# A change to a kernel

A Trainium2 kernel in raw Bass. Each change is traced through the code before it is run; then its result is given, and at the end why.

## The inputs

The reference program's inputs, by name, type and shape:

~~~text
x: float32 [16, 64, 256]
ctx_1024: float32 [16, 1601, 256]
L0_xattn_Wq: float32 [256, 256]
L0_xattn_bq: float32 [256]
L0_xattn_Wk: float32 [256, 256]
L0_xattn_bk: float32 [256]
L0_xattn_Wv: float32 [256, 256]
L0_xattn_bv: float32 [256]
L0_xattn_Wo: float32 [256, 256]
L0_xattn_bo: float32 [256]
L0_xattn_w1: float32 [64, 3]
L0_xattn_b1: float32 [64]
L0_xattn_w2: float32 [64, 64]
L0_xattn_b2: float32 [64]
L0_xattn_w3: float32 [1, 64]
L0_xattn_b3: float32 [1]
L0_attn_ln_g: float32 [256]
L0_attn_ln_b: float32 [256]
L0_attn_mix_w: float32 [256, 1, 3]
L0_attn_mix_b: float32 [256]
L0_attn_Wi: float32 [256, 256]
L0_attn_bi: float32 [256]
L0_attn_Wsin: float32 [256, 64]
L0_attn_bsin: float32 [64]
L0_attn_Wd: float32 [256, 64]
L0_attn_bd: float32 [64]
L0_attn_Wsel: float32 [256, 64]
L0_attn_bsel: float32 [64]
L0_attn_Wso: float32 [64, 256]
L0_attn_bso: float32 [256]
L0_attn_Wg: float32 [256, 256]
L0_attn_bg: float32 [256]
L0_attn_Wout: float32 [256, 256]
L0_attn_bout: float32 [256]
L0_ffn_w_gate: float32 [704, 256]
L0_ffn_w_up: float32 [704, 256]
L0_ffn_w_down: float32 [256, 704]
~~~

## The kernel

This version passes the check below. Parts that the changes do not touch are left out, as marked.

~~~python
from contextlib import ExitStack
import concourse.bass as bass
from concourse import mybir
ALU = mybir.AluOpType
ACT = mybir.ActivationFunctionType
AX = mybir.AxisListType
F32 = mybir.dt.float32
F32R = mybir.dt.float32r
I32 = mybir.dt.int32
P = 128
B = 16
SQ = 64
D = 256
DB = D // P
NTOK = B * SQ
TILES = NTOK // P
H = 16
HD = D // H
SK = 1601
NPAIR = H // 2
PPB = NPAIR // DB
QT4 = H // 4
RT = P // PPB
CH = [(0, 400), (400, 400), (800, 400), (1200, 401)]
NCH = len(CH)
CW = max(w for _, w in CH)
KTILES = (SK + P - 1) // P
KLAST = SK - (KTILES - 1) * P
KEVEN = KLAST + KLAST % 2
GW = 4 * P
S1U = NCH * NPAIR
VU = (KTILES + 1) // 2
S2U = VU * PPB
DH = 64
SD = 64
FF = 704
FT = (FF + P - 1) // P
FLAST = FF - (FT - 1) * P
FC = FF // 2
QB = 16
EPS = 1e-5
NPR = 5
VR = D + D // 2
NKF = 2
LOG_T_MAX = 2.302585092994046
LOG_T_MIN = -LOG_T_MAX
STEPS = S1U
HALF = P // 2
def before(u):
    return (u - 3, 0) if u >= 3 else ((S1U - 3, S1U - 2, S1U - 1)[(u + 1) % 3], 1)
def unit1(u):
    return u // NPAIR, S1_P[u]
PJ_PLAN = [(1, ("k", 4, 0)), (5, ("v", 4, 0)), (7, ("k", 5, 0)), (9, ("v", 5, 0)), (11, ("k", 6, 0)),
           (12, ("v", 6, 0)), (13, ("m",)), (17, ("k", 0, 1)), (19, ("v", 0, 1)), (21, ("k", 1, 1)), (23, ("v", 1, 1)),
           (25, ("k", 2, 1)), (27, ("v", 2, 1)), (29, ("k", 3, 1)), (31, ("v", 3, 1))]
N_M = sum(w[0] == "m" for _, w in PJ_PLAN)
N_OLD = sum(w[0] != "m" and w[-1] == 0 for _, w in PJ_PLAN)
N_NEW = len(PJ_PLAN) - N_M - N_OLD
CTX_AT = {1: (5, 0), 9: (6, 0), 11: (0, 1), 15: (1, 1), 20: (2, 1), 24: (3, 1), 28: (4, 1)}
UNTIL = [(lo + w - 1) // (2 * P) for lo, w in CH]
S2_IDLE = (36, 37)
S2_AT = [s for s in range(14, 14 + S2U + 2) if s not in S2_IDLE]
S1_P = [0, 1, 2, 3, 6, 7, 4, 5, 2, 3, 0, 1, 4, 5, 6, 7] + 2 * list(range(NPAIR))
STATS_AT = [1, 3, 8, 10]
MLP_AT = {5: 0, 6: 1, 7: 2}
N_MLP = len(MLP_AT)
W_AT, GELU_AT, C_AT = 2, 5, 9
FIN_AT = [14, 15]
QUERIES_AT = 22
COL = {}
for _n, _w in [("bq", 2), ("bk", 2), ("bv", 2), ("b1", 1), ("b2", 1), ("b3", 1), ("ln_g", 2), ("ln_b", 2),
               ("mix_w", 6), ("mix_b", 2), ("bi", 2), ("bsin", 1), ("bd", 1), ("bsel", 1), ("bso", 2), ("bg", 2)]:
    COL[_n] = sum(w for _, w in COL.values()), _w
NCOL = sum(w for _, w in COL.values())
NCST = 4
QN, QN_HEAD = 10, 6
WQ_CALLS = 6
WT_USES = 9
TL_USES = 15
NCONST, NLATE = 5 + 2 + 16, 8
SC_DIFF, SC_SUMS, SC_VAR, SC_CLIP, SC_N = 2, 7, 15, 16, 22
FIN_PV, FIN_RCP, FIN_N = 4, 6, 8
SETUP_KV = 6 * DB
SETUP_HALVES = SETUP_KV + 4
SETUP_MV = SETUP_LN = SETUP_HALVES + 2 * TILES
SETUP_ALL = SETUP_LN + TILES + DB + 3 + 3
WQ_SLOT = {0: {6: 0, 12: 1, 18: 2, 24: 3}, 1: {10: 4, 16: 5}}
W_SLOT = {1: {12: 0, 14: 1, 16: 2, 18: 3, 21: 4, 24: 5}, 2: {12: 6, 14: 7, 16: 8}}
T_AT = {"wo": 20, "h_t": 26, "state": 29, "u": 31, "g": 33, "y": 42, "out": 44, "x_t": 51, "gate0": 53, "up0": 55,
        "gate1": 57, "up1": 60, "h_t0": 75, "h_t1": 77, "down": 78}
LN_AT = [22, 24, 46]
X1_AT, Z_AT = 25, 43
QUANT_AT = {LN_AT[2] + 1: (0, range(0, 4), range(0, 5)), LN_AT[2] + 2: (0, range(5, 7), range(5, 10)),
            T_AT["up1"] + 2: (1, range(0, 2), range(0, 2)), T_AT["up1"] + 3: (1, range(2, 4), range(2, 5)),
            68: (1, range(5, 7), range(5, 10))}
QUANT_POOL_AT = {LN_AT[2] + 1: (0, range(4, 5)), LN_AT[2] + 2: (0, range(7, 10)), T_AT["up1"] + 3: (1, range(4, 5)),
                 68: (1, range(7, 10))}
TD_STEPS = ["x1a", "bn2", "ag2", "xin", "bn3", "ag3", "h0", "c1g0", "c1g1", "c2g0", "c2g1", "c3g0", "c3g1", "dec",
            "dec2", "drive", "selh", "zero", "scan", "ss", "gg", "y0", "y1", "x2a", "bn4", "ag4", "xn4", "gate0", "up0",
            "gate1", "up1", "outs"]
TD = {n: i for i, n in enumerate(TD_STEPS)}
TD_N = len(TD_STEPS)
TA_STEPS = ["ht0", "ht1", "xst", "dec", "sel", "u0", "u1", "g0", "g1", "xq", "th0", "th1", "hq0", "hq1"]
TA = {n: i for i, n in enumerate(TA_STEPS)}
TA_N = len(TA_STEPS)
TG_STEPS = ["xt", "var2", "rstd2", "var3", "rstd3", "x1", "base", "zm", "zt", "var4", "rstd4"]
TG = {n: i for i, n in enumerate(TG_STEPS)}
TG_N = len(TG_STEPS)
class Slot:
    def __init__(self, it, r, b=None, back=0):
        self.it, self.r, self.b, self.back = it, r, b, back
        self.first = 1 if b is None else 0
        self.par = r % 2
        self.tail = b is None or 3 <= b <= B + 2
        self.last = None
        if back == 0 and r == 1 and (b is None or 5 <= b <= B + 3):
            self.last = Slot(it, r, b, 1)
    def lin(self, k, c=0):
        return self.it * (2 * k) + (2 * k * self.first + k * self.r + c)
    def tile(self, k, c=0):
        return self.it * k + (c - k + k * self.first - k * self.back)
    def prev(self):
        if self.b is None:
            return Slot(self.it, self.r - 1)
        return Slot((self.b - 2) // 2, 1 + (self.b - 2) % 2, self.b - 1)
    def unit(self, step, lag):
        return (self, step - lag) if step >= lag else (self.prev(), STEPS + step - lag)
    def second(self, step, lag):
        at, s = (step - lag, self)
        if at < S2_AT[0]:
            at, s = STEPS + at, self.prev()
        return s, (S2_AT.index(at) if at in S2_AT else S2U)
    def td(self, name):
        return self.tile(TD_N, 1 if name is None else TD[name] + 2)
    def ta(self, name):
        return self.tile(TA_N, TA[name] + 1)
    def tg(self, name):
        return self.tile(TG_N, TG[name] + 1)
    def quant_alone(self):
        return self.b is not None and self.b >= B + 2
    def tl(self, use):
        return self.tile(TL_USES, use + 1)
    def qc(self, call):
        return self.tile(2 * QN, QN * (WQ_CALLS + call + 1))
    def q32(self, off):
        return self.it * 128 + 128 * ((self.r + off) // 2 + 1 + self.first)
    def context_at(self, step):
        return step in CTX_AT and self.has(*((-1, B - 2) if CTX_AT[step][1] else (0, B - 1)))
    def place(self, w, off):
        return (self.par + off + w) % NKF
    def has(self, lo, hi):
        return self.b is None or lo <= self.b <= hi
    def pj(self, n):
        if self.b is None:
            return self.lin(N_M + N_OLD + N_NEW, N_NEW + N_OLD + N_NEW - (N_M + N_OLD + N_NEW) + n)
        full = N_M + N_OLD + N_NEW
        if self.b == -1:
            return n
        if self.b == 0:
            return N_NEW + n
        if self.b <= B - 1:
            return N_NEW + N_OLD + N_NEW + full * (self.b - 1) + n
        return N_NEW + N_OLD + N_NEW + full * (B - 2) + N_M + N_OLD + n
    def after(self, what):
        return next(use + 1 for _, use, w in self.plan() if w == what)
    def plan(self):
        got = []
        for step, what in PJ_PLAN:
            if what[0] == "m":
                ok = self.has(1, B)
            elif what[-1] == 0:
                ok = self.has(0, B - 1)
            else:
                ok = self.has(-1, B - 2)
            if ok:
                got.append((step, self.pj(len(got)), what))
        return got
def need(eng, sem, value):
    if isinstance(value, int) and value <= 0:
        return
    eng.wait_ge(sem, value)
def run(eng, slot):
    for b in (-1, 0, 1, 2, 3, 4):
        slot(Slot((b - 1) // 2, 1 + (b - 1) % 2, b))
    with eng.bass.Fori(1, B // 2 - 2, engines=(eng.engine,), hint_back_edge=True) as it:
        slot(Slot(it, 1))
        slot(Slot(it, 2))
    for b in range(B - 1, B + 4):
        slot(Slot((b - 1) // 2, 1 + (b - 1) % 2, b))
def build(nc, t, q_dram, out):
    ctx = ExitStack()
    with ctx:
        def sb(name, shape, dt=F32):
            return ctx.enter_context(nc.sbuf_tensor(name, shape, dt))
        def ps(name):
            return ctx.enter_context(nc.psum_tensor(name, [P, 512], F32))
        def sem(name):
            return ctx.enter_context(nc.semaphore(name))
        ident = sb("ident", [P, P])
        blockmask = sb("blockmask", [P, 4])
        cst = sb("cst", [P, NCST])
        cols = sb("cols", [P, NCOL])
        bvs = sb("bvs", [P, DB, DB])
        bvp = sb("bvp", [P, DB])
        hmask = sb("hmask", [P, DB, H])
        halves = sb("halves", [P, 8])
        wo = sb("wo", [P, DB, D])
        wkv = sb("wkv", [P, 2, 2, DB, D], F32R)
        w1m = sb("w1m", [P, 3, DH])
        fm = sb("fm", [P, 3, 2, NPAIR])
        w2s = sb("w2s", [DH, P])
        w3b = sb("w3b", [DH, P])
        wi, wg2, wout = (sb(n, [P, DB, D]) for n in ("wi", "wg2", "wout"))
        wst = sb("wst", [P, 3, DB, SD])
        wso = sb("wso", [SD, D])
        late = sb("late", [P, 2 * FT * D + DB * FF])
        gate_raw, up_raw = (late[:, FT * D * i:FT * D * (i + 1)].rearrange("p (a b) -> p a b", b=D) for i in range(2))
        qt = late[:, 0:DB * NTOK].rearrange("p (a b) -> p a b", b=NTOK)
        down_raw = late[:, 2 * FT * D:2 * FT * D + DB * FF].rearrange("p (a b) -> p a b", b=FF)
        gate_t, up_t = (sb(n, [P, DB, FF]) for n in ("gate_t", "up_t"))
        down_t = sb("down_t", [P, FT, D])
        stage = sb("stage", [P, VU, DB, 2 * P])
        cr = sb("cr", [P, NKF, 2, DB, 2 * P], F32R)
        kt = [sb(f"kt{i}", [P, DB, SK + 2]) for i in range(2)]
        vt = [sb(f"vt{i}", [P, KTILES * VR]) for i in range(2)]
        xs = xn = vt[1][:, 0:TILES * D].rearrange("p (a b) -> p a b", b=D)
        xnt = kt[1][:, :, 0:NTOK]
        def vblocks(i):
            return vt[i][:, :].rearrange("p (k n) -> p k n", n=3 * HD)
        def vhead(i, k, m, g, r, j):
            at = VR * k + 3 * HD * (4 * g + 2 * (r // 2) + j) + HD * (r % 2)
            return vt[i][0:m, at:at + 2 * HD]
        qbd = [sb(f"qbd{i}", [P, DB, P]) for i in range(2)]
        q2bd = [sb(f"q2bd{i}", [P, DB, P]) for i in range(2)]
        sx = sb("sx", [P, DB, P])
        shrow = sb("shrow", [P, DB, P], F32R)
        ones_r = sb("ones_r", [P, P], F32R)
        ering = sb("ering", [P, 3, CW])
        pring = sb("pring", [P, NPR, GW])
        wk, wv = (pring[:, i, :].rearrange("p (a b) -> p a b", b=D) for i in range(2))
        wq = pring[:, 2, :].rearrange("p (a b) -> p a b", b=D)
        w1b = pring[:, 3, 0:3 * DH].rearrange("p (a b) -> p a b", b=DH)
        idle = sb("idle", [P, 1])
        ksum = sb("ksum", [P, DB, 2 * P + 1])
        negm = [sb(f"negm{i}", [P, NPAIR, NCH]) for i in range(2)]
        est = sb("est", [P, NPAIR, NCH, 6])
        feat = [sb(f"feat{i}", [P, 4, NPAIR]) for i in range(2)]
        st = sb("st", [P, 3, NPAIR, NCH])
        es = sb("es", [P, 2, NPAIR, NCH, 2])
        r8 = sb("r8", [P, 5, NPAIR])
        hm = sb("hm", [P, DB, H])
        hid = sb("hid", [DH, 2, H])
        lt = sb("lt", [P, 3, H])
        ccol = sb("ccol", [P, DB])
        fin = sb("fin", [P, 3, DB, SQ])
        attnt = sb("attnt", [P, DB, P])
        bns = sb("bns", [P, 8, 6])
        mv = sb("mv", [P, 8, 2])
        rstd = sb("rstd", [P, 8])
        powh = sb("powh", [P, 8])
        epst = sb("epst", [P, 8])
        taken = [0]
        def part(n):
            taken[0] += n
            return late[:, taken[0] - n:taken[0]]
# ... lines 266 to 311 left out
        def col(name, k=0, n=P):
            return cols[0:n, COL[name][0] + k:COL[name][0] + k + 1]
# ... lines 314 to 318 left out
            def wide(x):
                return x.unsqueeze(2).to_broadcast([P, nb, QB])
# ... lines 321 to 345 left out
        def blocks16(v):
            return v.rearrange("p (a b) -> p a b", b=QB)
        def hidden_rows(call):
            v = (xn4, hb)[call]
            return blocks16(v[:, :]), v.shape[1] // QB
        def weight_rows(call):
            if call < 4:
                v = (gate_raw, up_raw)[call // 2][:, 3 * (call % 2):3 * (call % 2) + 3, :].rearrange("p a b -> p (a b)")
            else:
                v = down_raw[:, call - 4, :]
            return blocks16(v), v.shape[1] // QB, QN * call
        block = ctx.enter_context(nc.Block())
        def bank_of(s, what):
            return tlp if s.b == -1 and what[0] == "v" else pjp
        def span(start, size):
            return slice(start, start + size) if isinstance(start, int) else bass.ds(start, size)
        @block.sync
        def _(sp):
            def rowblocks(name):
                return t[name].rearrange("(c p) n -> p c n", p=P)
            def load_context(w, batch):
                lo = 2 * P * w
                n = min(2 * P, SK - lo)
                sp.dma_start(stage[:, w, :, 0:n], t["ctx"][batch, :, lo:lo + n]
                             .rearrange("a (c p) k -> p (a c) k", p=P)).then_inc(ctx_in[w], 16)
# ... lines 371 to 398 left out
            def load_queries(par, start):
                src = q_dram[:, span(start, SQ)].rearrange("(g r d) n -> r d g n", g=DB, d=HD)
                for r in range(2 * PPB):
                    i = r % 2
                    sp.dma_start(qbd[par][HD * r:HD * r + HD, :, SQ * i:SQ * i + SQ], src[r, :, :, :]
                                 ).then_inc(q_in[par], 16)
            sp.wait_ge(q_zero, 1)
            load_queries(0, 0)
            def slot(s):
                if s.tail and s.r == 1:
# ... lines 409 to 411 left out
                    sp.dma_start(xt[:, :], t["x"][span(s.tile(P), P), :]).then_inc(xt_in, 16)
# ... lines 413 to 421 left out
                if s.last:
                    need(sp, td, s.last.td("outs"))
                    sp.dma_start(out[span(s.last.tile(P), P), :], outs[:, :]).then_inc(out_done, 16)
# ... lines 425 to 437 left out
        def _(pe):
# ... lines 439 to 508 left out
            def scores(s, u):
# ... lines 510 to 512 left out
                if u == 0:
                    need(pe, q_in[s.par], s.q32(0))
                if u == (NCH - 1) * NPAIR:
                    need(pe, ks_ready, s.lin(1, 1))
                was, back = before(u)
# ... lines 518 to 522 left out
            def unit2(v):
                k = 2 * (v // PPB)
                return k, (S1_P[S2_AT[v] % STEPS] + 2) % PPB, [min(P, SK - P * (k + i)) for i in range(min(2, KTILES - k))]
            def scores2(s, units):
                for v in units:
# ... lines 528 to 589 left out
                def blocks(w, rhs):
                    for g in range(DB):
                        for d in range(DB):
                            last = nc.tensor.matmul(tlp[:, P * g:P * g + P], w[:, d, P * g:P * g + P], rhs[:, d, :],
                                                    start=(d == 0), stop=(d == DB - 1))
                    return last
# ... lines 596 to 742 left out
            def gelu(s, n):
                need(act, mlp_full, s.lin(N_MLP, n + 1 - N_MLP))
                nc.scalar.activation(hid[:, n, :], tlp[0:DH, 0:H], ACT.Gelu,
                                     bias=col("b1" if n == 0 else "b2", 0, DH)).then_inc(mlp_free, 1)
            def split_context(s, w, off):
                need(act, ctx_in[w], s.lin(16, 16 * off + 16))
                if w < NKF:
                    need(act, pj_full, s.after(("v", VU + w - NKF, 0)) if s.has(0, B) else 0)
                elif ("v", w - NKF, off) in [what for _, _, what in s.plan()]:
                    need(act, pj_full, s.after(("v", w - NKF, off)))
                else:
                    need(act, pj_full, s.prev().after(("v", w - NKF, 1)))
                n = 2 * P if w < VU - 1 else KEVEN
                nc.scalar.activation(cr[:, s.place(w, off), 0, :, 0:n], stage[:, w, :, 0:n],
                                     ACT.Identity).then_inc(ctx_hi, 1)
            def exp1(s, u):
                c, p = unit1(u)
                w = CH[c][1]
                need(act, s1_max, s.lin(S1U, u + 1))
                was, back = before(u)
                need(act, s1_sum, s.lin(S1U, was + 1 - S1U * back))
                nc.scalar.activation(ering[:, u % 3, 0:w], s1p[u % 3][:, 0:w], ACT.Exp,
                                     bias=negm[s.par][:, p, c:c + 1]).then_inc(s1_exp, 1)
            def exp2(s, v):
                k = v // PPB
                m, n = (P, GW) if k < VU - 1 else (KLAST, GW // 2)
                need(act, s2_full, s.lin(S2U, v + 1 - S2U))
                last = v - NPR if v >= NPR else S2U - 1 - (S2U - 1 - v) % NPR - S2U
                need(act, pv_done, s.lin(S2U, last + 1 - S2U))
                nc.scalar.activation(pring[0:m, v % NPR, 0:n], s2p[v % 2][0:m, 0:n], ACT.Exp).then_inc(s2_exp, 1)
# ... lines 773 to 863 left out
        def _(pool):
# ... lines 865 to 871 left out
            def divide(s):
                need(pool, fin_c, s.lin(FIN_N, FIN_RCP - 2 * FIN_N))
                nc.gpsimd.tensor_tensor(fin[:, 1, :, :], fin[:, 1, :, :], fin[:, 2, :, :], ALU.mult).then_inc(fin_c, 1)
                need(pool, fin_c, s.lin(FIN_N, FIN_RCP + 1 - 2 * FIN_N))
                bv = bvp[:, :].unsqueeze(2).to_broadcast([P, DB, SQ])
                nc.gpsimd.tensor_tensor(attnt[:, :, SQ * s.par:SQ * s.par + SQ], fin[:, 1, :, :], bv,
                                        ALU.add).then_inc(fin_c, 1)
            def tail(s, pos):
                if pos == 0:
                    need(pool, xt_in, s.tile(16, 16))
# ... lines 882 to 899 left out
                if pos in QUANT_POOL_AT and not s.quant_alone():
                    call, ops = QUANT_POOL_AT[pos]
                    quantize(pool, nc.gpsimd, *hidden_rows(call), s.tile(2 * QN, QN * (WQ_CALLS + call)), ops)
            def key_sums(s, use, what):
                _, w, off = what
                m = 2 * P if w < VU - 1 else KLAST
                k = kt[(s.par + off) % 2]
                was = k[:, :, 0:m] if w == 1 else ksum[:, :, 0:m]
                need(pool, pj_free, use + 1)
                need(pool, ks_part, s.lin(VU - 1, (VU - 1) * off + w - 1))
                if w == 1:
                    need(pool, ks_ready, s.lin(1, off))
                nc.gpsimd.tensor_tensor(ksum[:, :, 0:m], was, k[:, :, 2 * P * w:2 * P * w + m],
                                        ALU.add).then_inc(ks_part, 1)
# ... lines 914 to 938 left out
        def _(dve):
            class Chain:
                def __init__(self, sem_, base):
                    self.sem, self.base, self.n = sem_, base, 0
                def __call__(self, ins, wait=True):
                    ins.then_inc(self.sem, 1)
                    self.n += 1
                    if wait:
                        dve.wait_ge(self.sem, self.base + self.n)
# ... lines 948 to 999 left out
            def weights(call):
                if call == 0:
                    dve.wait_ge(late_in, 16 * NLATE)
                else:
                    dve.wait_ge(qc, QN * call)
                quantize(dve, nc.vector, *weight_rows(call), range(QN_HEAD))
            def maxima(s, u):
                ch, p = unit1(u)
                w = CH[ch][1]
                need(dve, s1_full, s.lin(S1U, u + 1))
                if ch == NCH - 1:
                    nc.vector.tensor_copy(feat[s.par][:, 0:2, p], s1p[u % 3][:, w:w + 2])
                nc.vector.tensor_reduce(negm[s.par][:, p, ch:ch + 1], s1p[u % 3][:, 0:w], AX.X, ALU.max,
                                        negate=True).then_inc(s1_max, 1)
            def sums(s, u):
                ch, p = unit1(u)
                need(dve, s1_exp, s.lin(S1U, u + 1))
                nc.vector.bn_stats(est[:, p, ch, :], ering[:, u % 3, 0:CH[ch][1]]).then_inc(s1_sum, 1)
            def statistics(s, part):
# ... lines 1019 to 1021 left out
                def wide(x):
                    return x.unsqueeze(2).to_broadcast([P, NPAIR, NCH])
                if part == 0:
                    c = Chain(sc, s.lin(SC_N, -SC_N))
# ... lines 1026 to 1034 left out
                    c(nc.vector.tensor_tensor(
                        fm[:, 0:2, :, :], f[:, 0:2, :].unsqueeze(2).to_broadcast([P, 2, 2, NPAIR]),
                        cst[:, 0:2].unsqueeze(1).unsqueeze(3).to_broadcast([P, 2, 2, NPAIR]), ALU.mult))
                    assert c.n == SC_SUMS
                elif part == 1:
# ... lines 1040 to 1044 left out
                    c(nc.vector.tensor_tensor(both, both, st[:, 1:3, :, :].rearrange("p a b c -> p (a b c)").unsqueeze(2)
                                              .to_broadcast([P, 2 * NPAIR * NCH, 2]), ALU.mult))
                    c(nc.vector.tensor_reduce(r8[:, 0:2, :], es[:, :, :, :, :].rearrange("p a b c d -> p a b (c d)"),
                                              AX.X, ALU.add))
# ... lines 1049 to 1064 left out
                elif part == 3:
# ... lines 1066 to 1068 left out
                    c(nc.vector.tensor_tensor(hm[:, :, :], it_.unsqueeze(1).to_broadcast([P, DB, H]),
                                              hmask[:, :, :],
                                              ALU.mult), False)
                    c(nc.vector.tensor_scalar(r8[:, 0, :], lt[:, 2, 0:NPAIR], cst[:, 0:1], None, ALU.mult))
                    c(nc.vector.tensor_reduce(ccol[:, :], hm[:, :, :], AX.X, ALU.add), False)
                    c(nc.vector.scalar_tensor_tensor(out=r8[:, 1, :], in0=lt[:, 2, NPAIR:H], scalar=cst[:, 1:2],
                                                     in1=r8[:, 0, :], op0=ALU.mult, op1=ALU.add))
                    c(nc.vector.scalar_tensor_tensor(
# ... lines 1077 to 1083 left out
            def key_column(s, what):
                need(dve, ks_part, s.lin(VU - 1, (VU - 1) * (what[-1] + 1)))
                nc.vector.tensor_reduce(kt[(s.par + what[-1]) % 2][:, :, SK], ksum[:, :, :], AX.X,
                                        ALU.add).then_inc(ks_ready, 1)
# ... lines 1088 to 1101 left out
            def divide(s):
                c = Chain(fin_c, s.lin(FIN_N, FIN_PV - 2 * FIN_N))
                c(nc.vector.stream_shuffle(fin[:, 2, :, :], fin[:, 0, :, :], [(r + HD) % 32 for r in range(32)]))
                c(nc.vector.reciprocal(fin[:, 2, :, :], fin[:, 2, :, :]), False)
                assert FIN_PV + c.n == FIN_RCP
            def tail(s, pos, now):
                def chain(first):
                    return Chain(td, s.tile(TD_N, TD[first] + 1))
# ... lines 1110 to 1125 left out
                elif pos == LN_AT[1] + 1:
                    need(dve, tg, s.tg("rstd3"))
                    need(dve, td, s.td("ag3"))
                    need(dve, out_done, s.tile(16, 16))
# ... lines 1130 to 1201 left out
                if pos in QUANT_AT:
# ... lines 1203 to 1207 left out
                    quantize(dve, nc.vector, *hidden_rows(call), s.tile(2 * QN, QN * (WQ_CALLS + call)), ops)
# ... lines 1209 to 1238 left out
def kernel(**inputs):
# ... lines 1240 to 1244 left out
    t = {n: nc.dram_tensor(f"in_{n}", a.shape, mybir.dt.from_np(a.dtype), kind="ExternalInput").ap()
         for n, a in arrays.items()}
    q_dram = nc.dram_tensor("q_dram", (D, NTOK), F32, kind="Internal").ap()
    out = nc.dram_tensor("out_y", (NTOK, D), F32, kind="ExternalOutput").ap()
# ... lines 1249 to 1251 left out
def layout(inputs, np):
    v = {n: np.asarray(a) for n, a in inputs.items()}
    x_, a_ = "L0_xattn_", "L0_attn_"
    def c(a):
        return np.ascontiguousarray(a)
    def column(a):
        a = a.reshape(-1)
        if a.size == 1:
            return np.broadcast_to(a.reshape(1, 1), (P, 1))
        if a.size < P:
            return np.concatenate([a, np.zeros(P - a.size, a.dtype)]).reshape(P, 1)
        return a.reshape(-1, P).T
# ... lines 1264 to 1267 left out
    p = np.arange(P)
    head = np.zeros((P, QT4, 2, NPAIR), np.float32)
    for g in range(QT4):
        for j in range(2):
# ... lines 1272 to 1294 left out
~~~

## The check

Each version is built for the chip and then run in the instruction-level simulator with its race detector on. The run must end, and the outputs must be finite and agree with the reference within bounds. A version can fail by a data race, a semaphore race, a deadlock, NaN or inf, wrong values, a read of memory that it has not written, or a refusal by the build. The simulator fills memory that was never written with NaN and refuses most reads of bytes that still belong to an earlier tile.

## Change 1, to the kernel above

~~~diff
--- before.py
+++ after.py
@@ -50,7 +50,7 @@
     return (u - 3, 0) if u >= 3 else ((S1U - 3, S1U - 2, S1U - 1)[(u + 1) % 3], 1)
 def unit1(u):
     return u // NPAIR, S1_P[u]
-PJ_PLAN = [(1, ("k", 4, 0)), (5, ("v", 4, 0)), (7, ("k", 5, 0)), (9, ("v", 5, 0)), (11, ("k", 6, 0)),
+PJ_PLAN = [(1, ("k", 4, 0)), (3, ("v", 4, 0)), (5, ("k", 5, 0)), (9, ("v", 5, 0)), (11, ("k", 6, 0)),
            (12, ("v", 6, 0)), (13, ("m",)), (17, ("k", 0, 1)), (19, ("v", 0, 1)), (21, ("k", 1, 1)), (23, ("v", 1, 1)),
            (25, ("k", 2, 1)), (27, ("v", 2, 1)), (29, ("k", 3, 1)), (31, ("v", 3, 1))]
 N_M = sum(w[0] == "m" for _, w in PJ_PLAN)
@@ -58,7 +58,7 @@
 N_NEW = len(PJ_PLAN) - N_M - N_OLD
 CTX_AT = {1: (5, 0), 9: (6, 0), 11: (0, 1), 15: (1, 1), 20: (2, 1), 24: (3, 1), 28: (4, 1)}
 UNTIL = [(lo + w - 1) // (2 * P) for lo, w in CH]
-S2_IDLE = (36, 37)
+S2_IDLE = (38, 39)
 S2_AT = [s for s in range(14, 14 + S2U + 2) if s not in S2_IDLE]
 S1_P = [0, 1, 2, 3, 6, 7, 4, 5, 2, 3, 0, 1, 4, 5, 6, 7] + 2 * list(range(NPAIR))
 STATS_AT = [1, 3, 8, 10]
~~~

### Trace

1. Diff, hunk by hunk.
 - `PJ_PLAN`: ("v",4,0) moves from step 5 to 3, and ("k",5,0) from 7 to 5. Order and entry count are unchanged. It touches the projection bank(s), `cr`, `kt`, `vt`, and the `pj_full`/`pj_free` counts.
 - `S2_IDLE`: (36, 37) becomes (38, 39). It touches `S2_AT`, hence `second()` and the pair picked in `unit2`, and through those `s2p`, `pring` and the attention accumulation.

2. Constants. KTILES = ceil(1601/128) = 13, VU = 7, PPB = 8/2 = 4, S2U = 28, STEPS = 4*8 = 32, RT = 32. `range(14, 44)` holds 30 steps; removing two leaves 28, so the length still matches S2U under either version.

3. First hunk, counts. `plan()` numbers the accepted entries by position, `got.append((step, self.pj(len(got)), what))`. Order is unchanged, so every `after(what)` and `pj(n)` gives the same number as before. N_M = 1, N_OLD = 6, N_NEW = 8 stay. Counting closes.

4. First hunk, does `cr` hold the right block in time? ("v",4,0) reads the block w=4 split by the previous slot at CTX_AT step 28, the block ("k",4,0) already reads at step 1. ("k",5,0) at step 5 needs the split of w=5, placed by `CTX_AT` at step 1. That split has ("v",3,0) absent from the plan, so it waits `s.prev().after(("v", w - NKF, 1))`, the step-31 projection of the previous slot. That is earlier on the PE queue, so no cycle arises. w=6, at step 9, goes to the place of w=4 and waits `s.after(("v", w - NKF, off))`, i.e. ("v",4,0), now at step 3. This is easier to meet.

5. First hunk, does the earlier `vt` write meet a reader? Slot s writes `vt[par]` tiles 8 and 9 for itself. The second stage of slot s-1 still runs at steps up to 43-32 = 11, on the same parity. This last user of tiles 8 and 9 issued its scores for them, v=16..19 at steps 30..33, by step 33-32 = 1 of slot s. Its lagged value products are in left-out `values`; new writes to this parity already begin at step 19 of slot s-1, through off=1 entries the diff does not move. Nothing printed shows a new overlap. The bodies of `project` and `slot` are left out, so evacuation placement is not checked further.

6. Second hunk, positions. Old: v=0..21 at steps 14..35, v=22..27 at 38..43. New: v=0..23 at 14..37, v=24..27 at 40..43. Only v=22 and v=23 move, two steps earlier. Their keys are k = 2*(22//4) = 10, so tiles 10 and 11 (w=5), projected by step 9; the data is present. Counters in `exp2` go by v, and `pring` slot v % 5 waits `pv_done`. Order closes.

7. Does `unit2` still cover every pair? The line is `(S1_P[S2_AT[v] % STEPS] + 2) % PPB`. Each key block has four units, v = 4j..4j+3, which must give the four pairs 0..3 once each.
 - v=0..3, steps 14..17: S1_P = 6,7,0,1, pairs 0,1,2,3. Good.
 - v=16..19, steps 30..33: S1_P = 6,7,0,1, pairs 0,1,2,3. Good.
 - v=24..27, steps 40..43 (mod 32: 8..11): S1_P = 2,3,0,1, pairs 0,1,2,3. Good.
 - v=20..23 old, steps 34,35,38,39 (mod 32: 2,3,6,7): S1_P = 2,3,4,5, pairs 0,1,2,3. Good.
 - v=20..23 new, steps 34..37 (mod 32: 2..5): S1_P = 2,3,6,7, giving 4,5,8,9 mod 4 = 0,1,0,1. Pairs 2 and 3 are missing; 0 and 1 appear twice.

8. Consequence. For tiles 10 and 11 (256 of 1601 keys), pairs 0 and 1 are scored and accumulated twice, and pairs 2 and 3 never. Numerator and denominator both shift, so the softmax weights are distorted but finite: the other key blocks still feed every pair. The same happens in every batch. No semaphore depends on the pair, so counts stay balanced and nothing stalls.

9. Could a left-out line rescue it? `scores2` and `values` are partly left out; `unit2` itself is printed in full and names only these pairs. An assert on coverage is not printed.

10. Weighing. The projection move closes on printed lines. The idle-step move breaks pair coverage on every schedule, with legal accesses and finite numbers. The forecast is a completed run whose attention output disagrees with the reference.

Verdict before the run: it gives wrong values (chance of passing: 4 in 100).

### Result

The version produced NaN or inf.

~~~text
NonfiniteError: fin has 80 nonfinite elements, 0.48828125%
~~~

## Trying a fix

Step 7 found the fault: units 20 to 23 omit pairs 2 and 3. The 80 nonfinite elements in `fin` equal 5 times HD, likely five denominators that underflow without tiles 10 and 11. Step 8 assumed finite sums. `S1_P` must give steps 36 and 37 pairs 2 and 3.

~~~diff
--- before.py
+++ after.py
@@ -61,5 +61,5 @@
 S2_IDLE = (38, 39)
 S2_AT = [s for s in range(14, 14 + S2U + 2) if s not in S2_IDLE]
-S1_P = [0, 1, 2, 3, 6, 7, 4, 5, 2, 3, 0, 1, 4, 5, 6, 7] + 2 * list(range(NPAIR))
+S1_P = [0, 1, 2, 3, 4, 5, 6, 7, 2, 3, 0, 1, 4, 5, 6, 7] + 2 * list(range(NPAIR))
 STATS_AT = [1, 3, 8, 10]
 MLP_AT = {5: 0, 6: 1, 7: 2}
~~~

Steps 34 to 37 now read 2, 3, 4, 5 from `S1_P`, giving pairs 0, 1, 2, 3. The other six key blocks keep full coverage, since no active second-stage step falls on 38 or 39. The first stage still visits each pair once per chunk, and its semaphore counts go by u. The remaining risk is a left-out line tied to the old order or idle steps, or a hidden fault of the moved projections; both seem small. Chance of passing: 87 in 100.

The patched version passed the check.

The run confirms that restoring pairs 2 and 3 for tiles 10 and 11 removes the nonfinite values; the patched version was not run on a chip. It does not confirm that five denominators underflowed: that reading rests on input values and a message that names no instruction. The patch cures the fault and adds no wait. It gives up only the old first-stage pair order at steps 4 to 7. Both moves of the change stay, and no run tested either hunk alone.

## Why change 1 failed

The deciding rule comes from the code: the four second-stage units of each key block must meet the four pairs once each. Before the change, units 20 to 23 read entries 2, 3, 6 and 7 of `S1_P`, which covered every pair. Idle steps and table order fitted together. `divide` takes `nc.vector.reciprocal(fin[:, 2, :, :], ...)` with no floor. A chip would be harmed too, since the selection is fixed in the built program.

The trace in hindsight. Step 7 found the cause. Step 8 went wrong: "so the softmax weights are distorted but finite: the other key blocks still feed every pair". It assumed that feeding a pair from other blocks keeps its denominator above zero, and did not follow the sum into `divide`. Printed there is a bare `reciprocal`, and `exp2` shows an exponential with no per-unit maximum; both left a zero denominator open for a query whose weight sits in the lost keys. How many rows reach zero depends on the inputs, so wrong values were a fair second possibility, but "finite" was not established. Step 10 repeated it as "finite numbers". The recounts in steps 2, 6 and 7 hold. The moved projection entries stay in the patched version, which agrees with steps 3 to 5 finding no fault there.

To carry over. When idle steps of a schedule move and a unit's operand is picked by step through a table, recompute the table for each block and check that every pair occurs once. If keys drop out of an unfloored softmax sum, follow the sum to its reciprocal before calling the result finite.
